# A change to a kernel

A Trainium2 kernel in raw Bass. Each change is traced through the code before it is run; then its result is given, and at the end why.

## The inputs

The reference program's inputs, by name, type and shape:

~~~text
x: float32 [512, 512]
src: int32 [8704]
dst: int32 [8704]
edge_type_4: int32 [8704]
edge_weight: float32 [8704]
L0_gnn_Wqkv: float32 [1536, 512]
L0_gnn_bqkv: float32 [1536]
L0_gnn_Wo: float32 [512, 512]
L0_gnn_bo: float32 [512]
L0_gnn_W1: float32 [512, 512]
L0_gnn_b1: float32 [512]
L0_gnn_g1: float32 [512]
L0_gnn_beta1: float32 [512]
L0_gnn_g2: float32 [512]
L0_gnn_beta2: float32 [512]
L1_gnn_W: float32 [512, 512]
L1_gnn_b: float32 [512]
L2_gnn_self_W: float32 [512, 512]
L2_gnn_self_b: float32 [512]
L2_gnn_rel_W: float32 [4, 512, 512]
L2_gnn_rel_b: float32 [4, 512]
L2_gnn_ln1_w: float32 [512]
L2_gnn_ln1_b: float32 [512]
L2_gnn_W1: float32 [512, 1024]
L2_gnn_b1: float32 [1024]
L2_gnn_W2: float32 [1024, 512]
L2_gnn_b2: float32 [512]
L2_gnn_ln2_w: float32 [512]
L2_gnn_ln2_b: float32 [512]
L3_gnn_Wq: float32 [512, 512]
L3_gnn_Wk: float32 [512, 512]
L3_gnn_Wv: float32 [512, 512]
L3_gnn_Wo: float32 [512, 512]
L3_gnn_ln1_g: float32 [512]
L3_gnn_ln1_b: float32 [512]
L3_gnn_ln2_g: float32 [512]
L3_gnn_ln2_b: float32 [512]
L3_gnn_W1: float32 [512, 256]
L3_gnn_b1: float32 [256]
L3_gnn_W2: float32 [256, 512]
L3_gnn_b2: float32 [512]
~~~

## The kernel

This version passes the check below. Parts that the changes do not touch are left out, as marked.

~~~python
from contextlib import ExitStack
import numpy as np
import concourse.bass as bass
from concourse import mybir
F32, F32R = mybir.dt.float32, mybir.dt.float32r
F16, BF16 = mybir.dt.float16, mybir.dt.bfloat16
I32, U32, I16 = mybir.dt.int32, mybir.dt.uint32, mybir.dt.int16
ALU = mybir.AluOpType
ACT = mybir.ActivationFunctionType
AX_X = mybir.AxisListType.X
P = 128
N = 512
D = 512
T = N // P
K = D // P
# ... lines 16 to 20 left out
HEADS = 8
HD = D // HEADS
ITEMS = HEADS * T
# ... lines 24 to 38 left out
WEIGHTS = ([("w0_q", K, D), ("w0_k", K, D), ("w0_v", K, D), ("w0_o", K, D), ("w0_1", K, D), ("w1", K, D), ("w2_self", K, D)]
# ... lines 40 to 42 left out
W = {name: n for n, (name, _, _) in enumerate(WEIGHTS)}
QUARTERS = [(n, k) for n, (name, ks, _) in enumerate(WEIGHTS) for k in range(ks) if name != "w0_k"]
def psum_plan():
    plan, used = {}, [0] * 8
    def use(name, bank):
        plan[name] = (bank, used[bank])
        used[bank] += 1
    def attention(a):
        for m in range(ITEMS):
            use(("score", a, m), m % 4)
            use(("probT", a, m), 4 + m % 3)
        for p in range(HEADS // 2):
            use(("mix", a, p), 7 if p < 3 else 3)
    def tiles(name, first, n=4):
        for i in range(n):
            use((name, i), first + i % 4)
    for s in range(2):
# ... lines 60 to 66 stand in the diff
    tiles("turn0", 4)
    tiles("countsT", 0)
    tiles("f0", 4)
    tiles("z1", 0)
    tiles("g1", 4)
    tiles("turn1", 0)
    for r in range(4):
        for i in range(4):
            use(("msg", r, i), 4 + i)
    tiles("self2", 0)
    tiles("agg2", 0)
    tiles("turn2", 4)
    tiles("hid2", 0, 8)
    tiles("f2", 4)
# ... lines 81 to 87 stand in the diff
    tiles("hid3", 0, 4)
    tiles("f3", 4)
    return plan
# ... lines 91 to 93 left out
BATCHES = ITEMS // 4
# ... lines 95 to 97 left out
W_LAST = {"w0_q": ("q0", 3), "w0_k": ("k0", 3), "w0_v": ("v0", 3), "w0_o": ("o0", 3), "w0_1": ("f0", 3), "w1": ("g1", 3),
          "w2_self": ("self2", 3), **{f"w2_rel{r}": ("msg", r, 3) for r in range(4)}, "w2_1a": ("hid2", 3), "w2_1b": ("hid2", 7), "w2_2a": ("f2", 3), "w2_2b": ("f2", 3),
          "w3_q": ("q3", 3), "w3_k": ("k3", 3), "w3_v": ("v3", 3), "w3_o": ("o3", 3), "w3_1": ("hid3", 3), "w3_2": ("f3", 3)}
def build(nc, x0, x0t, edges, edge_rows, edge_w, weights, rows_of, cols_of, rel_b, ident_d, iota_d, later_d, out):
# ... lines 102 to 104 left out
    with ExitStack() as ctx:
# ... lines 106 to 118 left out
        bank = [ctx.enter_context(nc.psum_tensor(f"bank{b}", [P, 512], F32)) for b in range(8)]
        ident = sb("ident", [P, P], F32)
        early = region([("iota", [P, 2 * N], F16)], [("call_b", [P, 2, N], I16)])
        iota = early["iota"]
        ident_r = sb("ident_r", [P, P], F32R)
# ... lines 124 to 160 left out
        second = sb("second", [P, 1], F32)
# ... lines 162 to 173 left out
        hidden, rows, whole, counts0, minus, offset = (ab[k] for k in ("hidden", "rows", "whole", "counts0", "minus", "offset"))
# ... lines 175 to 196 left out
        normed = [sem(f"normed{L}") for L in range(10)]
# ... lines 198 to 203 left out
        def wait_freed(eng, name):
            b, n = PLAN[name]
            eng.wait_ge(free[b], n + 1)
        def frees(ins, name):
            ins.then_inc(free[PLAN[name][0]], 1)
            return ins
        def ps(name):
            return bank[PLAN[name][0]]
        def chainer(eng, semaphore):
            count = [0]
            def link(ins):
                count[0] += 1
                ins.then_inc(semaphore, 1)
                eng.wait_ge(semaphore, count[0])
# ... lines 218 to 223 left out
        def _(sp_):
# ... lines 225 to 230 left out
            eng.dma_start(ident[:], ident_d).then_inc(s["ld_ident"], 16)
            eng.wait_ge(s["rows_clear"], 1)
            for n, name in enumerate(("b0_o", "b0_1", "b2_self", "b2_2")):
                eng.dma_start(rows[32 * n:32 * n + 2, :], rows_of[name].to_broadcast([2, D])).then_inc(s["ld_bias"], 16)
# ... lines 235 to 237 left out
            def raw(q):
                n, k = QUARTERS[q]
# ... lines 240 to 248 left out
            eng.dma_start(y[:], weights["w0_k"].rearrange("(k p) n -> p k n", p=P)).then_inc(s["ld_k"], 16)
# ... lines 250 to 256 left out
                eng.wait_ge(scattered[k], 16 * len(range(k, CHUNKS, WINDOW)))
            eng.dma_start(nbias[:], by_tile(bias_dram)).then_inc(s["bias_loaded"], 16)
            eng.wait_ge(s["bias_loaded"], 16)
            eng.dma_start(x[:], x0.rearrange("(i p) d -> p i d", p=P)).then_inc(s["ld_x"], 16)
            for q in range(8, len(QUARTERS)):
                if q == QUARTERS.index((6, 3)):
                    eng.wait_ge(s["cph_ready"], T)
                    eng.wait_ge(s["cpl_ready"], T)
                    load_par(4, "g0_2")
                    eng.wait_ge(s["res_ready"], T)
                    load_par(1, "b1")
                    eng.wait_ge(normed[0], T)
# ... lines 269 to 275 left out
                if q == QUARTERS.index((7, 0)):
# ... lines 277 to 279 left out
            for i in range(T):
                if i < T - 2:
                    eng.wait_ge(normed[9], i + 1)
# ... lines 283 to 287 left out
        def _(pool):
            link = chainer(pool, s["pool_chain"])
            def cast(n):
                name, ks, width = WEIGHTS[n]
                if n >= WSLOTS:
                    before = WEIGHTS[n - WSLOTS][0]
                    wait_full(pool, W_LAST[before])
                pool.dma_start(wh[n % WSLOTS][:, 0:ks, 0:width], weights[name].rearrange("(k p) d -> p k d", p=P)).then_inc(s[f"cast{n % 2}"], 16)
            def low(n, parts=None):
                _, ks, width = WEIGHTS[n]
                if n >= 3:
                    pool.wait_ge(s[f"cast{n % 2}"], 16 * (n // 2 - (0 if n % 2 else 1)))
                for k in range(ks) if parts is None else parts:
                    q = QUARTERS.index((n, k))
                    pool.wait_ge(s[f"ld_w{q % 3}"], 16 * (q // 3 + 1))
                    if n < 3:
                        pool.wait_ge(s["w_high"], q + 1)
                    pool.tensor_tensor(wl[n % WSLOTS][:, k, 0:width], wraw[:, q % 3, 0:width], wh[n % WSLOTS][:, k, 0:width],
                                       ALU.subtract).then_inc(s["w_low"], 1)
            pool.memset(minus[:], -18.0).then_inc(s["centre_set"], 1)
            pool.memset(offset[:], 4736.0).then_inc(s["centre_set"], 1)
# ... lines 309 to 315 stand in the diff
                    pool.wait_ge(s["inverse"], c + 1)
                    pool.tensor_scalar(sp[m % SP][:], sp[m % SP][:], scale[:, c:c + 1], 1.0 if mask is None else mask(i), ALU.mult, ALU.mult)\
# ... lines 318 to 323 stand in the diff
                    pool.tensor_tensor(y[:, i, :], x[:, i, :], par[:, slot, :], ALU.add).then_inc(s["res_ready"], 1)
            pool.wait_ge(s["hot_ready"], 2)
            pool.memset(nbias[:], -8.0 * MASK).then_inc(s["bias_init"], 1)
            pool.wait_ge(s["bias_init"], 1)
            for i in range(T):
                link(pool.affine_select(out=nbias[:, i, :], in_=nbias[:, i, :], pattern=[[-1, N]], compare_op=ALU.not_equal,
                                        fill=0.0, base=P * i, channel_multiplier=1))
            pool.dma_start(by_tile(bias_dram), nbias[:]).then_inc(s["bias_cleared"], 16)
            for f in range(K):
                pool.wait_ge(s["x_high"], f + 1)
                pool.wait_ge(s["hot_ready"], RING + 1 + f)
                pool.tensor_tensor(tl[:, f, :], y[:, f, :], th[:, f, :], ALU.subtract).then_inc(s["x_low"], 1)
            pool.wait_ge(s["bias_cleared"], 16)
            for c in range(CHUNKS):
                if c in LOWS_AT:
                    low(*LOWS_AT[c])
# ... lines 340 to 342 left out
                    pool.wait_ge(scattered[c % WINDOW], 16 * (c // WINDOW))
                pool.indirect_dma_start(out=bias_dram, out_offset=bass.IndirectOffsetOnAxis(ap=cell_at[:, c:c + 1], axis=0),
# ... lines 345 to 361 stand in the diff
            pool.wait_ge(normed[3], T)
            low(8)
            cast(9)
            low(9)
            cast(10)
            low(10)
            cast(11)
            low(11)
            cast(12)
            low(12)
            pool.wait_ge(s["bias3_ready"], T)
            pool.wait_ge(ld_par[4], 32)
            for i in range(T):
                pool.tensor_tensor(y[:, i, :], x[:, i, :], par[:, 4, :], ALU.add).then_inc(s["res_ready"], 1)
            cast(13)
            pool.wait_ge(normed[4], T)
            low(13)
            cast(14)
            low(14)
            cast(15)
            low(15)
            cast(16)
            cast(17)
            pool.wait_ge(normed[6], T)
            low(16)
            low(17)
# ... lines 388 to 396 stand in the diff
        def _(pe):
            def begin(name):
                b, n = PLAN[name]
                if n:
                    pe.wait_ge(free[b], n)
            def finish(mm, name):
                mm.then_inc(full[PLAN[name][0]], 1)
            def bias(name, n):
                begin(name)
                pe.matmul(ps(name)[:], masks[:, n, :], add2[:], start=True, stop=False)
            def half_columns(name, w, count, t, src, ln, late):
                w_ready(w)
                for part in range(2):
                    cut = slice(2 * P * part, 2 * P * (part + 1))
                    turned(t, 2 * part)(0)
                    turned(t, 2 * part + 1)(0)
                    for f in range(count):
                        if part == 0:
                            begin((name, f))
                        for k in range(K):
                            weight_h, weight_l = w_tile(w, f)(k)
# ... lines 418 to 421 left out
                        if part == 1:
                            finish(mm, (name, f))
                        elif f in late:
                            turn(t, src, ln, late[f])
            def product(name, left, right, ks=K, start=True, stop=True, ready=None):
                for k in range(ks):
                    if ready is not None:
                        ready(k)
                    (ah, al), (bh, bl) = left(k), right(k)
                    pe.matmul(ps(name)[:], al, bh, start=start and k == 0, stop=False)
                    pe.matmul(ps(name)[:], ah, bl, start=False, stop=False)
                    mm = pe.matmul(ps(name)[:], ah, bh, start=False, stop=stop and k == ks - 1)
                return mm
            def w_ready(n):
                pe.wait_ge(s["w_low"], QUARTERS.index((n, WEIGHTS[n][1] - 1)) + 1)
            def w_tile(n, c=None):
                def get(k):
                    cut = slice(0, WEIGHTS[n][2]) if c is None else slice(c * P, (c + 1) * P)
                    return wh[n % WSLOTS][:, k, cut], wl[n % WSLOTS][:, k, cut]
                return get
            def t_tile(i=None):
                cut = slice(0, N) if i is None else slice(i * P, (i + 1) * P)
                return lambda k: (th[:, k, cut], tl[:, k, cut])
            def chunk(c, total_c, sweep, slot, names, last):
                pe.wait_ge(s["hot_ready"], total_c)
                for n, name in enumerate(names):
# ... lines 448 to 450 left out
                    if last:
                        finish(mm, name)
                if not last:
                    mm.then_inc(s[f"hot_used{sweep}"], 1)
            def sweep(w, blocks, before, names):
                for name in names:
                    begin(name)
# ... lines 458 to 467 left out
                else:
# ... lines 469 to 471 left out
                    for n, name in enumerate(names):
                        i, kind = n % T, n // T
                        for slot in range(RING - 2, RING):
                            mm = pe.matmul(ps(name)[:], hot[:, slot, 0, i * P:(i + 1) * P], hot[:, slot, 1 + kind, :],
# ... lines 476 to 487 stand in the diff
                    ready(i)
                    begin((name, i))
                    finish(product((name, i), t_tile(i), w_tile(w), ks), (name, i))
            def row_tile(name, i, w, add, ready):
                bias((name, i), add)
                finish(product((name, i), t_tile(i), w_tile(w), K, start=False, ready=ready), (name, i))
            def turn(t, src, ln, i):
                pe.wait_ge(normed[ln], i + 1)
                begin((f"turn{t}", i))
                for f in range(K):
                    mm = pe.transpose(ps((f"turn{t}", i))[:, f * P:(f + 1) * P], src[:, i, f * P:(f + 1) * P], ident[:])
                finish(mm, (f"turn{t}", i))
            def turned(t, i):
# ... lines 501 to 507 stand in the diff
                        if q >= ITEMS // 2:
                            break
                        if q % T == 0:
                            pe.wait_ge(s["q_ready"], first + q // T + 1)
                            pe.wait_ge(s["k_ready"], first + q // T + 1)
                        for part, (left, right) in enumerate(((ql, kh), (qh, kl), (qh, kh))):
                            for m in (2 * q, 2 * q + 1):
                                p, i, e, hd = item(m)
                                rows_ = slice(HD * e, HD * e + HD)
                                if part == 0:
                                    begin(("score", a, m))
                                mm = pe.matmul(ps(("score", a, m))[:], left[rows_, p, i * P:(i + 1) * P], right[rows_, p, :],
                                               start=part == 0, stop=part == 2)
                                if part == 2:
                                    finish(mm, ("score", a, m))
                    for t in range(4 * b - 4, 4 * b):
                        if 0 <= t < ITEMS:
                            pe.wait_ge(s["scaled"], base + t + 1)
                            begin(("probT", a, t))
# ... lines 527 to 532 stand in the diff
                        if j == 0:
                            for t in range(PAIR * p + PAIR - 3, PAIR * p + PAIR):
                                wait_freed(pe, ("probT", a, t))
                            if p == 0:
                                pe.wait_ge(s["v_ready"], v_done)
                            begin(name)
                        for e in range(2):
                            hd = 2 * p + e
                            mm = pe.matmul(ps(name)[HD * e:HD * e + HD, :], v[:, j, hd * HD:(hd + 1) * HD],
                                           probT[:, hd % 4, j, :], start=j == 0, stop=j == T - 1, skip_group_check=True)
                        if j == T - 1:
                            finish(mm, name)
            pe.wait_ge(s["centre_set"], 3)
            before = 0
            for c in range(2):
# ... lines 548 to 557 stand in the diff
            for i in range(T):
                row_tile("o0", i, 3, 0, mixed(0, i))
                if i >= 2:
                    turn(0, h, 0, i - 2)
            for i in range(T):
                begin(("countsT", i))
                pe.wait_ge(s["cpl_ready"], T)
                for j in range(T):
                    target, cut = ps(("countsT", i))[:, j * P:(j + 1) * P], slice(i * P, (i + 1) * P)
                    pe.matmul(target, cpl[:, j, cut], ident_r[:], start=True, stop=False)
                    mm = pe.matmul(target, cph[:, j, cut], ident_r[:], start=False, stop=True)
                finish(mm, ("countsT", i))
            w_ready(4)
# ... lines 571 to 576 left out
            def by_source(names, rowh, rowl, high, low, count, ready):
                for k in range(T):
                    ready(k)
                    for f in range(K):
                        if k == 0:
                            begin(names[f])
                        cut = slice(f * P, (f + 1) * P)
                        pe.matmul(ps(names[f])[:], rowl[:, k, cut], high[:, k, :], start=k == 0, stop=False)
                        pe.matmul(ps(names[f])[:], rowh[:, k, cut], low[:, k, :], start=False, stop=False)
                        mm = pe.matmul(ps(names[f])[:], rowh[:, k, cut], high[:, k, :], start=False, stop=k == T - 1)
                        if k == T - 1:
                            finish(mm, names[f])
            by_source([("z1", f) for f in range(K)], rowh1, rowl1, cph, cpl, 0,
                      lambda k: (pe.wait_ge(s["cpl_ready"], k + 1), pe.wait_ge(s["rowl_ready"], k + 1)))
            w_ready(5)
            for i in range(T):
                begin(("g1", i))
                finish(product(("g1", i), t_tile(i), w_tile(5), ready=(lambda k: wait_freed(pe, ("z1", k))) if i == 0 else None), ("g1", i))
# ... lines 595 to 633 left out
            w_ready(12)
            for f in range(4):
                name = ("hid2", 4 + f)
                begin(name)
                finish(product(name, w_tile(12, f), t_tile()), name)
            def first_half(i):
                name, cut = ("f2", i), slice(i * P, (i + 1) * P)
                bias(name, 3)
                product(name, lambda k: (hidh[:, k, cut], hidl[:, k, cut]), w_tile(13), K, start=False, stop=False,
                        ready=(lambda k: pe.wait_ge(s["hidl_ready"], k + 1)) if i == 0 else None)
            def second_half(i):
                name, cut = ("f2", i), slice(i * P, (i + 1) * P)
                finish(product(name, lambda k: (hidh[:, 4 + k, cut], hidl[:, 4 + k, cut]), w_tile(14), K, start=False,
                               ready=(lambda k: pe.wait_ge(s["hidl_ready"], 4 + k + 1)) if i == 0 else None), name)
            w_ready(13)
            first_half(0)
            first_half(1)
            w_ready(14)
# ... lines 652 to 659 left out
            w_ready(15)
            for i in range(T):
# ... lines 662 to 664 left out
                begin(("v3", i))
                turned(3, i)(0)
                finish(product(("v3", i), t_tile(i), w_tile(15), ready=third_turn if i == 2 else None), ("v3", i))
# ... lines 668 to 675 stand in the diff
                finish(product(("o3", i), t_tile(i), w_tile(18), ready=mixed(3, i)), ("o3", i))
                if i >= 2:
                    turn(4, h, 7, i - 2)
            w_ready(19)
            for part in range(2):
                cut = slice(2 * P * part, 2 * P * (part + 1))
                turned(4, 2 * part)(0)
                turned(4, 2 * part + 1)(0)
                for f in range(2):
                    name = ("hid3", 2 * part + f)
                    begin(name)
                    for k in range(K):
                        weight_h, weight_l = w_tile(19, f)(k)
# ... lines 689 to 692 left out
                    finish(mm, name)
                    if part == 0:
                        turn(4, h, 7, 2 + f)
            w_ready(20)
            pe.wait_ge(s["add2_ready"], 4)
            for i in range(T):
                name, cut = ("f3", i), slice(i * P, (i + 1) * P)
                bias(name, 0)
                finish(product(name, lambda k: (hidh[:, k, cut], hidl[:, k, cut]), w_tile(20), 2, start=False,
                               ready=(lambda k: pe.wait_ge(s["hidl_ready"], 8 + i + k + 1)) if i % 2 == 0 else None), name)
        @block.scalar
        def _(act):
            link = chainer(act, s["act_chain"])
            def load_par(slot, name):
                act.dma_start(par[:, slot, :], rows_of[name].to_broadcast([P, D])).then_inc(ld_par[slot], 16)
            def high(name, dst, semaphore):
                wait_full(act, name)
                act.copy(dst, ps(name)[:]).then_inc(semaphore, 1)
# ... lines 711 to 715 left out
            def deviation(L, i, t):
                c = 4 * L + i
                act.wait_ge(summed[L], i + 1)
                link(act.activation(waste[L > 3][:], t, ACT.Square, bias=neg[:, c:c + 1], accum_out=square[:, c:c + 1]))
                act.activation(std[:, c:c + 1], square[:, c:c + 1], ACT.Sqrt, bias=const[:, 0:1], scale=1 / D).then_inc(dev[L], 1)
            def normalise(L, i):
                c = 4 * L + i
# ... lines 723 to 729 stand in the diff
                    act.activation(sp[m % SP][:], sp[m % SP][:], ACT.Exp, bias=peak[:, c:c + 1], scale=-1.0,
                                   accum_out=total[:, c:c + 1]).then_inc(s["exped"], 1)
                def even_row(t):
                    p, i, e, hd = item(t)
                    if hd >= 4:
                        wait_full(act, ("mix", a, p - 2))
                    wait_full(act, ("probT", a, t))
                    frees(act.copy(probT[:, hd % 4, :, i * P:(i + 1) * P],
                                   ps(("probT", a, t))[:].rearrange("p (j n) -> p j n", j=T)), ("probT", a, t))
                for b in range(BATCHES + 1):
                    if b >= 5 and b % 2:
                        mixed(a, (b - 5) // 2)
                    if b < BATCHES:
                        exponent(4 * b)
                    if b:
                        even_row(4 * b - 4)
                    if b < BATCHES:
                        exponent(4 * b + 1)
                    if b:
                        even_row(4 * b - 2)
# ... lines 750 to 755 stand in the diff
                high(("mix", a, p), th[:, p, :], s["th_ready"])
            act.wait_ge(s["row_keys"], 1)
# ... lines 758 to 762 left out
            for k in range(4):
                cut = slice(k * E // 4, (k + 1) * E // 4)
                act.dma_start(keyb[:, cut], keys_dram[:, cut].to_broadcast([P, E // 4])).then_inc(ld_keys[k], 16)
            def weight_high(q):
                n, k = QUARTERS[q]
# ... lines 768 to 778 left out
            def nearest(source, slot, to):
                link(act.activation(whole[:, slot, :], source, ACT.Identity, bias=const[:, 1:2], scale=1 / BASE))
                act.activation(to, whole[:, slot, :], ACT.Identity, bias=const[:, 2:3]).then_inc(s["hi_ready"], 1)
            for i in range(T):
                wait_full(act, ("counts", 0, i))
                frees(act.copy(packed[:, i, :], ps(("counts", 0, i))[:]), ("counts", 0, i))
# ... lines 785 to 789 left out
            act.wait_ge(s["unpacked"], 8)
            for b in range(8):
                wait_full(act, ("counts", 1, b))
                if b >= 4:
                    act.wait_ge(s["unpacked"], 8 + b - 3)
                nearest(ps(("counts", 1, b))[:], b % 2, packed[:, b % 4, :])
            for f in range(K):
# ... lines 797 to 807 stand in the diff
                act.copy(cph[:, i, :], call_of[i // 2][:, i % 2, :]).then_inc(s["cph_ready"], 1)
            deviation(0, 0, h[:, 0, :])
# ... lines 810 to 814 left out
            for i in range(T):
                wait_full(act, ("countsT", i))
                frees(act.activation(nbias[:, i, :], ps(("countsT", i))[:], ACT.Identity, accum_out=deg[:, 1, i:i + 1]), ("countsT", i))
            for i in range(T):
                wait_freed(act, ("countsT", i))
                act.sem_inc(s["counts_back"], 1)
# ... lines 821 to 884 left out
            for f in range(8):
# ... lines 886 to 888 left out
                frees(act.activation(hidden[:, f % 4, :], ps(("hid2", f))[:], ACT.Gelu, bias=cols[:, 8 + f:9 + f]), ("hid2", f))
# ... lines 890 to 906 left out
            act.wait_ge(s["res_ready"], 2 * T)
            act.dma_start(par[0:2, 4, :], rows_of["b3_2"].to_broadcast([2, D])).then_inc(s["ld_bias"], 16)
# ... lines 909 to 917 stand in the diff
            turned(4, 0)
            deviation(7, 2, h[:, 2, :])
            turned(4, 1)
            deviation(7, 3, h[:, 3, :])
            def half_hidden(part, f):
                name, cut = ("hid3", 2 * part + f), slice(2 * P * part, 2 * P * (part + 1))
                wait_full(act, name)
                frees(act.activation(hidden[:, f, cut], ps(name)[:, 0:2 * P], ACT.Relu, bias=cols[:, 16 + f:17 + f]), name)
# ... lines 926 to 941 left out
        def _(dve):
            link = chainer(dve, s["dve_chain"])
            def low(name, dst, highs, count):
                dve.wait_ge(highs, count)
                frees(dve.tensor_tensor(dst[0], ps(name)[:] if dst[2] is None else dst[2](ps(name)[:]), dst[1], ALU.subtract), name)
            def turned(t, i):
                cut = slice(i * P, (i + 1) * P)
                low((f"turn{t}", i), (tl[:, :, cut], th[:, :, cut], lambda a: a.rearrange("p (f n) -> p f n", f=K)),
                    s["th_ready"], (4, 12, 16, 20, 28)[t] + i + 1)
            def sum_done(L, i):
                c = 4 * L + i
                dve.tensor_scalar(neg[:, c:c + 1], total_z[:, c:c + 1], -1 / D, None, ALU.mult).then_inc(summed[L], 1)
# ... lines 954 to 965 left out
            def affine(L, i, gain, add):
                nm, r = reciprocal_of(L, i)
                link(dve.scalar_tensor_tensor(out=h[:, i, :], in0=h[:, i, :], scalar=nm, in1=par[:, gain, :], op0=ALU.add, op1=ALU.mult))
                dve.scalar_tensor_tensor(out=h[:, i, :], in0=h[:, i, :], scalar=r, in1=par[:, add, :], op0=ALU.mult, op1=ALU.add)\
                    .then_inc(normed[L], 1)
# ... lines 971 to 977 left out
            def shift_of(L, i):
                c = 4 * L + i
                nm, r = reciprocal_of(L, i)
                dve.tensor_tensor(shift[:, c:c + 1], nm, r, ALU.mult).then_inc(shifted[L], 1)
            def standard(L, i):
                nm, r = reciprocal_of(L, i)
                dve.tensor_scalar(x[:, i, :], h[:, i, :], nm, r, ALU.add, ALU.mult).then_inc(normed[L], 1)
            dve.wait_ge(s["ld_edge"], 16)
            link(dve.tensor_copy(ef[:], ei[:]))
            src, dst, typ = ef[:, 0, :], ef[:, 1, :], ef[:, 2, :]
# ... lines 988 to 1001 left out
            def settle(c, group, half):
                dve.wait_ge(s["dups"], group * 2 + (half + 1))
                at = c + 2 * half
                dve.scalar_tensor_tensor(out=cell_at[:, bass.ds(at, 2)], in0=dup[:, bass.ds(at, 2)], scalar=OUT_OF_RANGE,
                                         in1=key[:, bass.ds(at, 2)], op0=ALU.mult, op1=ALU.add).then_inc(s["placed"], 1)
            def build_chunk(j, slot):
                dve.tensor_scalar(hot[:, slot, 0, :], iota[:, 0:N], ef[:, 0, bass.ds(j, 1)], None, ALU.is_equal)
                dve.tensor_scalar(hot[:, slot, 1:3, :].rearrange("p a n -> p (a n)"), iota[:], pair_dst[:, bass.ds(j, 1)],
                                  digit[:, bass.ds(j, 1)], ALU.is_equal, ALU.mult).then_inc(s["hot_ready"], 1)
# ... lines 1011 to 1027 left out
            dve.sem_inc(s["const_ready"], 1)
# ... lines 1029 to 1034 left out
            def bias_rows(raw, rows_, count):
                dve.tensor_copy(add2[rows_, :], raw).then_inc(s["add2_ready"], 1)
                dve.wait_ge(s["add2_ready"], count + 1)
                dve.scalar_tensor_tensor(out=add2[rows_, :], in0=add2[rows_, :].bitcast(F32), scalar=second[rows_, :], in1=raw, op0=ALU.mult,
                                         op1=ALU.add).then_inc(s["add2_ready"], 1)
            def build_masks():
                link(dve.tensor_scalar(masks[:].rearrange("p a n -> p (a n)"), iota[:, 0:4 * P], 0.0, None, ALU.mult))
                for n in range(4):
                    rows_ = slice(32 * n, 32 * n + 2)
                    dve.tensor_scalar(masks[rows_, n, :], iota[rows_, 0:P], 0.0, 1.0, ALU.mult, ALU.add).then_inc(s["masks_ready"], 1)
# ... lines 1045 to 1065 left out
            def rest_of(pair, tile, count):
                dve.wait_ge(s["hi_ready"], count)
                dve.scalar_tensor_tensor(out=counts0[:, pair, 0, tile, :], in0=counts0[:, pair, 1, tile, :], scalar=-BASE,
                                         in1=packed[:, 4 * pair:4 * pair + 4, :][:, tile, :], op0=ALU.mult, op1=ALU.add)\
                    .then_inc(s["unpacked"], 1)
# ... lines 1071 to 1079 left out
            def new_rest(b):
                name = ("counts", 1, b)
                dve.wait_ge(s["hi_ready"], 8 + b + 1)
                frees(dve.scalar_tensor_tensor(out=packed[:, 4 + b % 4, :], in0=packed[:, b % 4, :], scalar=-BASE, in1=ps(name)[:], op0=ALU.mult, op1=ALU.add), name)
            def both_sums(b):
                pair, i = b // 4, b % 4
                dve.scalar_tensor_tensor(out=counts[:, pair, 1, i, :], in0=packed[:, b % 4, :], scalar=2 * MIDDLE, in1=counts0[:, pair, 1, i, :],
                                         op0=ALU.add, op1=ALU.add)
                wait_freed(dve, ("counts", 1, b))
                dve.scalar_tensor_tensor(out=counts[:, pair, 0, i, :], in0=packed[:, 4 + b % 4, :], scalar=2 * MIDDLE, in1=counts0[:, pair, 0, i, :],
                                         op0=ALU.add, op1=ALU.add).then_inc(s["unpacked"], 1)
# ... lines 1091 to 1094 left out
            new_rest(0)
            mark_two(second_left, 1)
            dve.sem_inc(s["dups_done"], 1)
            new_rest(1)
            both_sums(0)
            new_rest(2)
            both_sums(1)
            new_rest(3)
            both_sums(2)
            both_sums(3)
# ... lines 1105 to 1130 stand in the diff
                link(dve.tensor_tensor(to[:], to[:], counts[:, 1, 0, both, :], ALU.add))
                link(dve.tensor_tensor(to[:], to[:], counts[:, 1, 1, both, :], ALU.add))
# ... lines 1133 to 1152 stand in the diff
                    wait_full(dve, name)
                    if m >= SP:
                        wait_full(dve, ("probT", a, m - SP))
                    frees(dve.tensor_tensor_reduce(sp[m % SP][:], ps(name)[:], nbias[:, item(m)[1], :], -HD ** -0.5, 3e38, ALU.add, ALU.min,
                                                   peak[:, c:c + 1]), name)
                def inverse_of(t):
                    c = base + t
                    dve.wait_ge(s["exped"], c + 1)
                    dve.reciprocal(scale[:, c:c + 1], total[:, c:c + 1]).then_inc(s["inverse"], 1)
                def odd_row(t):
                    p, i, e, hd = item(t)
                    if hd >= 4:
                        wait_full(dve, ("mix", a, p - 2))
                    wait_full(dve, ("probT", a, t))
# ... lines 1167 to 1173 stand in the diff
                        if b >= 5 and b % 2:
                            mixed(a, (b - 5) // 2)
                        peak_of(4 * b + 1)
                    if b:
                        odd_row(4 * b - 3)
                    if b < BATCHES:
                        inverse_of(4 * b)
                        peak_of(4 * b + 2)
                        inverse_of(4 * b + 1)
                    if b:
                        odd_row(4 * b - 1)
# ... lines 1185 to 1190 stand in the diff
                mixed(a, 3)
            def mixed(a, p):
                base = 0 if a == 0 else 24
                low(("mix", a, p), (tl[:, p, :], th[:, p, :], None), s["th_ready"], base + p + 1)
# ... lines 1195 to 1201 stand in the diff
            dve.wait_ge(ld_par[2], 16)
            dve.wait_ge(ld_par[3], 16)
# ... lines 1204 to 1225 left out
            def scaled_low(i):
                dve.wait_ge(s["rowh_ready"], i + 1)
                dve.scalar_tensor_tensor(out=rowl1[:, i, :], in0=x[:, i, :], scalar=deg[:, 3, i:i + 1], in1=rowh1[:, i, :],
                                         op0=ALU.mult, op1=ALU.subtract).then_inc(s["rowl_ready"], 1)
# ... lines 1230 to 1245 left out
            def message_add(r, i):
                name = ("msg", r, i)
                wait_full(dve, name)
                dve.tensor_tensor(ps(name)[:], ps(name)[:], rel_add[:, r, :], ALU.add).then_inc(s["msg_added"], 1)
            def message_low(r, i):
# ... lines 1251 to 1253 left out
                dve.sem_inc(s["msgl_ready"], 1)
# ... lines 1255 to 1302 left out
            def mask_and_log(i):
                dve.wait_ge(s["log_ready"], i + 1)
                dve.scalar_tensor_tensor(out=nbias[:, i, :], in0=y[:, i, :], scalar=8.0, in1=nbias[:, i, :], op0=ALU.mult,
                                         op1=ALU.add).then_inc(s["bias3_ready"], 1)
# ... lines 1307 to 1330 left out
            def hid_low(f, count):
                dve.wait_ge(s["hidh_ready"], count)
                dve.tensor_tensor(hidl[:, f, :], hidden[:, f % 4, :], hidh[:, f, :], ALU.subtract).then_inc(s["hidl_ready"], 1)
# ... lines 1334 to 1352 left out
            def value_rows(i):
                wait_full(dve, ("v3", i))
                frees(dve.tensor_copy(v[:, i, :], ps(("v3", i))[:]), ("v3", i))
                wait_freed(dve, ("v3", i))
                dve.sem_inc(s["v_ready"], 1)
# ... lines 1358 to 1362 left out
            dve.wait_ge(s["ld_bias"], 80)
            wait_full(dve, ("f2", T - 1))
# ... lines 1365 to 1373 stand in the diff
            centre(7, 1, ("o3", 1), x[:, 1, :])
            affine(7, 0, 2, 3)
# ... lines 1376 to 1382 left out
            def half_low(part, f):
                cut = slice(2 * P * part, 2 * P * (part + 1))
                dve.wait_ge(s["hidh_ready"], 8 + 2 * part + f + 1)
                dve.tensor_tensor(hidl[:, f, cut], hidden[:, f, cut], hidh[:, f, cut], ALU.subtract).then_inc(s["hidl_ready"], 1)
# ... lines 1387 to 1403 left out
            for i in (T - 2, T - 1):
                nm, r = reciprocal_of(9, i)
                dve.tensor_scalar(x[:, i, :], h[:, i, :], nm, r, ALU.add, ALU.mult).then_inc(s["end_normed"], 1)
# ... lines 1407 to 1455 left out
~~~

## The check

Each version is built for the chip and then run in the instruction-level simulator with its race detector on. The run must end, and the outputs must be finite and agree with the reference within bounds. A version can fail by a data race, a semaphore race, a deadlock, NaN or inf, wrong values, a read of memory that it has not written, or a refusal by the build. The simulator fills memory that was never written with NaN and refuses most reads of bytes that still belong to an earlier tile. The race detector takes semaphore waits and drains, with what follows from them, as order. Queue order serves between TensorE's matmuls and transposes, except in the row-tile case below; on another engine it does not order a compute instruction's write after an earlier compute instruction's read, whatever the distance. It also counts as data races, when nothing orders them, two engines on one PSUM bank and 32-partition quadrant, reads included; two matmuls from different row tiles of one tiling mode into one bank and quadrant; and two Pool instructions in which different Q7 cores both read or both write the same 16 partitions, the cores being counted from each operand's start partition. A wait on an engine's compute instruction covers its earlier compute instructions. Most reads of SBUF or PSUM bytes last written under another tensor's name are refused, padding included.

## Change 1, to the kernel above

~~~diff
--- before.py
+++ after.py
@@ -60,7 +60,8 @@
         for b in range(8):
             use(("counts", s, b), b)
     tiles("q0", 0)
-    tiles("k0", 4)
+    for f in range(K):
+        use(("k0", f), 7 if f else 4)
     tiles("v0", 0)
     attention(0)
     tiles("o0", 0)
@@ -81,7 +82,8 @@
     tiles("turn3", 0)
     tiles("v3", 4)
     tiles("q3", 0)
-    tiles("k3", 4)
+    for f in range(K):
+        use(("k3", f), 7 if f else 4)
     attention(3)
     tiles("o3", 0)
     tiles("turn4", 4)
@@ -309,7 +311,7 @@
             pool.wait_ge(s["centre_set"], 2)
             pool.memset(offset[0:4, :], 4768.0).then_inc(s["centre_set"], 1)
             pool.memset(rows[:], 0.0).then_inc(s["rows_clear"], 1)
-            def scale_rows(a, base, mask, work):
+            def scale_rows(a, base, mask, work, asked):
                 for m in range(ITEMS):
                     p, i, e, hd = item(m)
                     c = base + m
@@ -318,6 +320,8 @@
                         .then_inc(s["scaled"], 1)
                     if m in work:
                         low(*work[m])
+                    if m == 11:
+                        cast(asked)
             def next_residual(a, slot):
                 wait_full(pool, ("score", a, ITEMS - 1))
                 for i in range(T):
@@ -345,17 +349,15 @@
                                         in_=ewn[:, c:c + 1], in_offset=None,
                                         bounds_check=CELLS - 1, oob_is_err=False).then_inc(scattered[c % WINDOW], 16)
             cast(3)
-            pool.wait_ge(s["call_summed"], 2)
-            low(3)
-            cast(4)
             cast(5)
-            scale_rows(0, 0, None, {4 + 3 * j: (n, [f]) for j, (n, f) in enumerate((n, f) for n in (4, 5) for f in range(K))})
+            scale_rows(0, 0, None, {6 + 3 * j: (n, [f]) for j, (n, f) in enumerate((n, f) for n in (3, 4) for f in range(K))}, 4)
             pool.wait_ge(s["ld_x"], 16)
             pool.wait_ge(ld_par[1], 16)
             next_residual(0, 1)
             cast(6)
             cast(7)
             pool.wait_ge(normed[2], T)
+            low(5)
             low(6)
             low(7)
             cast(8)
@@ -388,9 +390,8 @@
             cast(18)
             low(18)
             cast(19)
-            cast(20)
             scale_rows(3, ITEMS, lambda i: deg[:, 4, i:i + 1],
-                       {4 + 3 * j: (n, [f]) for j, (n, f) in enumerate([(19, 0), (19, 1), (19, 2), (19, 3), (20, 0), (20, 1)])})
+                       {4 + 3 * j: (n, [f]) for j, (n, f) in enumerate([(19, 0), (19, 1), (19, 2), (19, 3), (20, 0), (20, 1)])}, 20)
             pool.wait_ge(ld_par[1], 48)
             next_residual(3, 1)
         @block.tensor
@@ -476,12 +477,14 @@
                                            start=False, stop=slot == RING - 1, skip_group_check=True)
                         finish(mm, name)
             def columns(name, w, ready, ks=K, n=K):
-                if w != W["w0_k"]:
-                    w_ready(w)
+                w_ready(w)
                 ready(0)
                 for f in range(n):
                     begin((name, f))
                     finish(product((name, f), w_tile(w, f), t_tile(), ks), (name, f))
+            def key_column(name, w, f):
+                begin((name, f))
+                finish(product((name, f), w_tile(w, f), t_tile()), (name, f))
             def rows(name, w, ready, ks=K):
                 w_ready(w)
                 for i in range(T):
@@ -501,7 +504,7 @@
                 return lambda k: wait_freed(pe, (f"turn{t}", i)) if k == 0 else None
             def mixed(a, i):
                 return lambda k: wait_freed(pe, ("mix", a, k)) if i == 0 else None
-            def attention(a, base):
+            def attention(a, base, keys, w):
                 first, v_done = 4 * (a // 3), 4 * (a // 3 + 1)
                 for b in range(BATCHES + 2):
                     for q in (2 * b, 2 * b + 1):
@@ -527,6 +530,8 @@
                             for j in range(T):
                                 mm = pe.transpose(ps(("probT", a, t))[:, j * P:(j + 1) * P], sp[t % SP][:, j * P:(j + 1) * P], ident[:])
                             finish(mm, ("probT", a, t))
+                    if b < K - 1:
+                        key_column(keys, w, b + 1)
                     quarters = [(p, j) for p in range(HEADS // 2) for j in range(T) if min(2 * p + 3 + j // 2, BATCHES + 1) == b]
                     for p, j in quarters:
                         name = ("mix", a, p)
@@ -548,10 +553,11 @@
                 sweep(1 + c, CBLOCKS[c], before, [("counts", c, b) for b in range(8)])
                 before += CBLOCKS[c] * RING
             columns("q0", 0, lambda i: pe.wait_ge(s["x_low"], K))
-            columns("k0", 1, lambda i: pe.wait_ge(s["k_low"], K))
+            pe.wait_ge(s["k_low"], K)
+            key_column("k0", 1, 0)
             rows("v0", 2, lambda i: None)
             pe.wait_ge(s["ld_ident"], 16)
-            attention(0, 0)
+            attention(0, 0, "k0", 1)
             pe.wait_ge(s["add2_ready"], 2)
             pe.wait_ge(s["masks_ready"], 4)
             w_ready(3)
@@ -668,8 +674,9 @@
                 if i == 0:
                     turn(3, x, 6, 2)
             columns("q3", 16, lambda i: None)
-            columns("k3", 17, lambda i: None)
-            attention(3, ITEMS)
+            w_ready(17)
+            key_column("k3", 17, 0)
+            attention(3, ITEMS, "k3", 17)
             w_ready(18)
             for i in range(T):
                 begin(("o3", i))
@@ -723,7 +730,7 @@
                 act.wait_ge(shifted[L], i + 1)
                 act.activation(x[:, i, :], h[:, i, :], ACT.Identity, bias=shift[:, c:c + 1], scale=rstd[:, c:c + 1]).then_inc(normed[L], 1)
                 act.wait_ge(normed[L], i + 1)
-            def attention(a, base):
+            def attention(a, base, key_high):
                 def exponent(m):
                     wait_freed(act, ("score", a, m))
                     c = base + m
@@ -750,6 +757,8 @@
                     if b < BATCHES:
                         exponent(4 * b + 2)
                         exponent(4 * b + 3)
+                    if b < K - 1:
+                        key_high(b + 1)
                 for p in range(2, HEADS // 2):
                     mixed(a, p)
             def mixed(a, p):
@@ -797,11 +806,13 @@
                 wait_full(act, ("q0", f))
                 act.activation(qh[:, f, :], ps(("q0", f))[:], ACT.Identity, bias=cols[:, f:f + 1]).then_inc(s["q_high"], 1)
             act.wait_ge(s["hi_ready"], 16)
-            act.wait_ge(s["add2_ready"], 2)
-            for f in range(K):
+            def first_key_high(f):
+                if f == 1:
+                    act.wait_ge(s["add2_ready"], 2)
                 wait_full(act, ("k0", f))
                 act.activation(kh[:, f, :], ps(("k0", f))[:], ACT.Identity, bias=cols[:, 4 + f:5 + f]).then_inc(s["k_high2"], 1)
-            attention(0, 0)
+            first_key_high(0)
+            attention(0, 0, first_key_high)
             roots_next()
             act.wait_ge(s["call_summed"], T)
             for i in range(T):
@@ -909,9 +920,10 @@
             turned(3, 3)
             for f in range(K):
                 high(("q3", f), qh[:, f, :], s["q_high"])
-            for f in range(K):
+            def key_high(f):
                 high(("k3", f), kh[:, f, :], s["k_high2"])
-            attention(3, ITEMS)
+            key_high(0)
+            attention(3, ITEMS, key_high)
             roots_next()
             deviation(7, 0, h[:, 0, :])
             deviation(7, 1, h[:, 1, :])
@@ -1105,26 +1117,6 @@
             for f in range(K):
                 dve.wait_ge(s["k_high"], f + 1)
                 dve.tensor_tensor(wl[1][:, f, :], y[:, f, :], wh[1][:, f, :], ALU.subtract).then_inc(s["k_low"], 1)
-            new_rest(4)
-            both_sums(4)
-            build_masks()
-            dve.wait_ge(s["ld_ident"], 16)
-            link(dve.tensor_reduce(second[:], ident[:, 1::32], AX_X, ALU.add))
-            link(dve.tensor_scalar(second[:], second[:], -1.0, None, ALU.mult))
-            new_rest(5)
-            both_sums(5)
-            dve.wait_ge(s["ld_bias"], 64)
-            bias_rows(rows[:], slice(0, P), 0)
-            for b in (6, 7):
-                new_rest(b)
-                both_sums(b)
-            link(dve.tensor_copy(ident_r[:], ident[:]))
-            def part_low(name, f, dst, top, add, highs, done):
-                dve.wait_ge(highs, f + 1 if name[-1] == "0" else K + f + 1)
-                frees(dve.scalar_tensor_tensor(out=dst[:, f, :], in0=ps((name, f))[:], scalar=add, in1=top[:, f, :], op0=ALU.add,
-                                               op1=ALU.subtract), (name, f))
-                wait_freed(dve, (name, f))
-                dve.sem_inc(done, 1)
             def call_sum(half):
                 both, to = slice(2 * half, 2 * half + 2), call_of[half]
                 link(dve.tensor_tensor(to[:], counts[:, 0, 0, both, :], counts[:, 0, 1, both, :], ALU.add))
@@ -1133,20 +1125,39 @@
                 for i in (2 * half, 2 * half + 1):
                     cut = slice(i * P, (i + 1) * P)
                     dve.tensor_tensor(to[:, i % 2, cut], to[:, i % 2, cut], ident[:], ALU.add).then_inc(s["call_summed"], 1)
-            dve.wait_ge(s["unpacked"], 16)
-            call_sum(1)
+            def part_low(name, f, dst, top, add, highs, done):
+                dve.wait_ge(highs, f + 1 if name[-1] == "0" else K + f + 1)
+                frees(dve.scalar_tensor_tensor(out=dst[:, f, :], in0=ps((name, f))[:], scalar=add, in1=top[:, f, :], op0=ALU.add,
+                                               op1=ALU.subtract), (name, f))
+                wait_freed(dve, (name, f))
+                dve.sem_inc(done, 1)
+            new_rest(4)
             dve.wait_ge(s["ld_cols"], 16)
             for f in range(K):
                 part_low("q0", f, ql, qh, cols[:, f:f + 1], s["q_high"], s["q_ready"])
-            for f in range(K):
+            def first_key_low(f):
                 part_low("k0", f, kl, kh, cols[:, 4 + f:5 + f], s["k_high2"], s["k_ready"])
+            both_sums(4)
+            new_rest(5)
+            both_sums(5)
+            first_key_low(0)
+            for b in (6, 7):
+                new_rest(b)
+                both_sums(b)
+            build_masks()
+            dve.wait_ge(s["ld_ident"], 16)
+            link(dve.tensor_reduce(second[:], ident[:, 1::32], AX_X, ALU.add))
+            link(dve.tensor_scalar(second[:], second[:], -1.0, None, ALU.mult))
+            link(dve.tensor_copy(ident_r[:], ident[:]))
+            dve.wait_ge(s["ld_bias"], 64)
+            bias_rows(rows[:], slice(0, P), 0)
             dve.wait_ge(ld_par[0], 16)
             for i in range(T):
                 wait_full(dve, ("v0", i))
                 frees(dve.tensor_tensor(v[:, i, :], ps(("v0", i))[:], par[:, 0, :], ALU.add), ("v0", i))
                 wait_freed(dve, ("v0", i))
                 dve.sem_inc(s["v_ready"], 1)
-            def attention(a, base):
+            def attention(a, base, key_low):
                 dve.wait_ge(s["bias_loaded" if a == 0 else "bias3_ready"], 16 if a == 0 else T)
                 def peak_of(m):
                     name, c = ("score", a, m), base + m
@@ -1167,7 +1178,7 @@
                     frees(dve.tensor_copy(probT[:, hd % 4, :, i * P:(i + 1) * P],
                                           ps(("probT", a, t))[:].rearrange("p (j n) -> p j n", j=T)), ("probT", a, t))
                 for b in range(BATCHES + 1):
-                    if b:
+                    if b >= K:
                         inverse_of(4 * b - 1)
                     if b < BATCHES:
                         peak_of(4 * b)
@@ -1185,6 +1196,9 @@
                     if b < BATCHES:
                         peak_of(4 * b + 3)
                         inverse_of(4 * b + 2)
+                    if b < K - 1:
+                        inverse_of(4 * b + 3)
+                        key_low(b + 1)
                 mixed(a, 2)
                 if a == 0:
                     call_sum(0)
@@ -1195,7 +1209,12 @@
             def call_low(i):
                 dve.wait_ge(s["cph_ready"], i + 1)
                 dve.tensor_tensor(cpl[:, i, :], call_of[i // 2][:, i % 2, :], cph[:, i, :], ALU.subtract).then_inc(s["cpl_ready"], 1)
-            attention(0, 0)
+            def first_keys_low(f):
+                if f == 2:
+                    dve.wait_ge(s["unpacked"], 16)
+                    call_sum(1)
+                first_key_low(f)
+            attention(0, 0, first_keys_low)
             call_low(0)
             call_low(1)
             dve.wait_ge(s["ld_x"], 16)
@@ -1365,9 +1384,10 @@
             bias_rows(par[0:2, 4, :], slice(0, 2), 2)
             for f in range(K):
                 part_low("q3", f, ql, qh, 0.0, s["q_high"], s["q_ready"])
-            for f in range(K):
+            def key_low(f):
                 part_low("k3", f, kl, kh, 0.0, s["k_high2"], s["k_ready"])
-            attention(3, ITEMS)
+            key_low(0)
+            attention(3, ITEMS, key_low)
             dve.wait_ge(ld_par[2], 48)
             dve.wait_ge(ld_par[3], 48)
             centre(7, 0, ("o3", 0), x[:, 0, :])
~~~

### Trace

1. Hunks in order, without judgement.
 - `psum_plan`: `k0` and `k3` move from banks 4..7 to banks 4,7,7,7.
 - Pool `scale_rows`: new argument `asked`, with `cast(asked)` after m == 11.
 - Pool stream: `wait_ge(call_summed, 2)`, `low(3)` and `cast(4)` leave their place. The order becomes `cast(3)`, `cast(5)`, `scale_rows(...)` with low parts of 3 and 4 and `cast(4)` inside. `low(5)` moves after `cast(7)`. For attention 3, `cast(20)` moves inside. Touched: `wh`, `wl`, `wraw`, `cast0`, `cast1`, `w_low`.
 - PE: `columns` always calls `w_ready`. `key_column` is added, one column before attention and three in trips b = 0, 1, 2.
 - ACT: `key_high(b + 1)` goes inside attention, and the `add2_ready` wait moves to f == 1.
 - DVE: preparation is reordered, key lows go inside attention, `call_sum(1)` goes into f == 2, and `inverse_of` is rearranged.

2. PSUM plan. Bank 7 is now used by `counts` 1/7, then `k0` 1, 2, 3, then `mix` 0, 1, 2. PE issues `key_column` at b = 0, 1, 2. `mix` 0 first begins where `min(2 * p + 3 + j // 2, ...)` equals b, so at b = 3. The order matches the plan. Bank 4 holds `k0` 0 and then `probT` 0, 3, 6; PE issues them in that order. Attention 3 is alike: `v3` on bank 7, then `k3` 1..3, then the mixes. Each `begin` waits for the previous user's `free`. Closed.

3. Can the new key columns deadlock? Trip b = 0: PE does scores 0..3, which need `k_ready` 1, given by `first_key_low(0)` before attention. It then issues column 1 on bank 7, freed by `new_rest(7)`. ACT does exponents 0..3 and `key_high(1)`. DVE does peaks 0..3, inverses 0..3, then `key_low(1)`, giving `k_ready` 2. PE asks for 2 at q = 4, which is b = 2. Trip b = 2: column 3 needs bank 7 freed by `key_low(2)` at the end of DVE trip 1. The transposes before it need `scaled` 8, and Pool has inverses 0..7 by then. The last demand is q = 12 at b = 6 for `k_ready` 4, given at DVE trip 2. No cycle.

4. Inverse counts. Trips 0, 1, 2 end with `inverse_of(4 * b + 3)`, covering 3, 7, 11. The head call `if b >= K` covers 15 at b = 4, through 31 at b = 8. Every t appears once and in rising order, so Pool's `s["inverse"], c + 1` matches.

5. `cast(4)` at m == 11 waits `wait_full` on `("k0", 3)`, if slot reuse is three as `wl[1]` and `wh[1]` for `w0_k` suggest. Column 3 follows transposes t = 4..7, which need `scaled` 8. Pool has passed m = 11, so they are met. For attention 3, `cast(20)` waits `("k3", 3)` at the same place, and `low(20)` starts at m = 16. No cycle.

6. Overwrite of `th` and `tl` while columns 1..3 still read them: `mixed(a, p)` writes `th[:, p, :]` after `wait_full` or `low` of mix p. The mix matmuls are issued after the key matmuls; the Trainium skill's tensor-engine page states that matmuls start and complete in program order. Closed.

7. DVE preparation. `part_low("q0", ...)` now runs after `new_rest(4)` and before `both_sums(4)`. ACT's q highs follow `nearest` for b = 7, which asks `unpacked` 12, given by `both_sums(3)`. No cycle. Does `ql`, or `kh[:, 0]` written before `add2_ready` 2, share bytes with `counts0`, `packed` or `rows`? The region lines are left out, so this is not decided. `call_sum(1)` still follows `build_masks`, whose `iota` shares the `early` region with `call_b`, and `s["unpacked"], 16` is awaited.

8. Cast semaphores. `cast(n)` increments `s[f"cast{n % 2}"]` by 16. `low(n)` for n >= 3 waits `16 * (n // 2 - (0 if n % 2 else 1))`.
 - n = 3: `cast1` >= 16.
 - n = 5: `cast1` >= 32.
 - n = 7: `cast1` >= 48.
 - n = 4: `cast0` >= 16.
 Before the change the stream was `cast(3)`, `low(3)`, `cast(4)`, `cast(5)`. The wait of `low(3)` on `cast1` >= 16 stood before `cast(5)` was issued, so only `cast(3)` could meet it.

9. After the change `cast(3)` and `cast(5)` are issued one after the other, both on `cast1`. Does anything between them wait for `cast(3)`? `cast(5)` first runs `wait_full(pool, W_LAST[before])`, which is `("v0", 3)` if slots number three. `v0` is a product of `w_tile(2)` and `t_tile`, neither of which depends on `cast(3)`. No other line stands between. The removed `call_summed` wait is a DVE count and did not cover the DMA either; the removed `low(3)` did.

10. Does the first `low(3, [0])`, at m = 6, see one meaning of `cast1` >= 16? The two DMAs can be in flight together, each adding 16 in single steps from 16 engines. The Trainium skill's DMA page says that DMAs through one queue are not ordered in their completion, and that when two in flight share one semaphore a wait for the first's count can pass on the second's early increments. It calls for one semaphore per in-flight slot. The value 16 can come from any mix of the two casts. Passing m = 0..5 waits on `inverse` and issues `tensor_scalar`; none of those waits names `cast1`. Time makes completion likely but is not order. The wait can thus be met by different increments, and `low(3)` reads `wh[3 % WSLOTS]` behind it.

11. The same fault may appear a second time. `cast(6)`, `cast(7)`, `wait_ge(normed[2], T)`, `low(5)`: `cast1` >= 32 is now asked with `cast(7)` already issued. `cast(7)` waits on the last use of weight 4, not on `cast(5)`. Formerly `low(5)` stood in `scale_rows`, before `cast(7)`. Does PE need `cast(5)` before then? `w_ready(5)` waits on `w_low` of weight 5, which comes only from `low(5)`.

12. Even casts: `cast(4)` at m = 11, `low(4)` at m = 18, 21, 24, 27, then `cast(6)`. One in flight at a time. In attention 3, `cast(18)`, `low(18)`, `cast(19)`, then `cast(20)`: `cast0` has 8 casts complete before 20, and `low(20)` asks 144 = 9 * 16. Clean.

13. Ranking. Steps 2 to 6 close. The hidden region layout in step 7 stays open. The fault of steps 9 and 10 follows from the printed order and is met first: two casts outstanding on `cast1` with a wait for only the first 16. The possible repeat at `low(5)` is second. The counts are reachable, so no hang follows, and the likely simulated values would be right. The forecast is that the race detector reports a semaphore race on `cast1` at `low(3)`.

Verdict before the run: it fails with a semaphore race (chance of passing: 12 in 100).

### Result

The version failed with a semaphore race.

~~~text
SemaphoreRace: Pool (I-635) waits for semaphore $128 cast1 >= 16, which can be met by Pool (I-617) (incremented it to 16) and also by Pool (I-619) (incremented it to 32): on hardware the wait may pass after either.
~~~

## Trying a fix

Steps 9 and 10 found it: I-617 is `cast(3)`, I-619 `cast(5)`, and I-635 the wait of `low(3)` for `cast1 >= 16`. A wait between the casts orders them. `low(5)` also moves before `cast(7)`, still outside `scale_rows`.

~~~diff
--- before.py
+++ after.py
@@ -350,4 +350,5 @@
                                         bounds_check=CELLS - 1, oob_is_err=False).then_inc(scattered[c % WINDOW], 16)
             cast(3)
+            pool.wait_ge(s["cast1"], 16)
             cast(5)
             scale_rows(0, 0, None, {6 + 3 * j: (n, [f]) for j, (n, f) in enumerate((n, f) for n in (3, 4) for f in range(K))}, 4)
@@ -355,8 +356,8 @@
             pool.wait_ge(ld_par[1], 16)
             next_residual(0, 1)
+            low(5)
             cast(6)
             cast(7)
             pool.wait_ge(normed[2], T)
-            low(5)
             low(6)
             low(7)
~~~

Each `cast1` DMA is now issued only after the previous one's full count, and no count changes. The earlier `low(5)` likely spares a deadlock: SP's loads before `(6, 3)` seem to need it, and `load_par(4, "g0_2")` follows them, ahead of `normed[2]`. The new wait cannot close a cycle. The main risk is the removed `call_summed` wait or the moved DVE preparation, if left-out regions share bytes. Chance of passing: 66 in 100.

The patched version passed the check.

The pass confirms that the two edits together close the reported race on `cast1`; no run tested either alone, and the patched version was not run on a chip. The patch cures the fault. It gives up the overlap of `cast(3)` with `cast(5)` and the change's place for `low(5)` after `cast(7)`. Issuing `cast(5)` after the last `low(3)` part, at m = 15, with `low(5)` still before `cast(7)`, should also order the counts; no run tested it. The deadlock in the forecast rests on left-out lines.

## Why change 1 failed

The rule is the Trainium skill's, on its DMA page: two DMAs in flight on one semaphore can fill each other's count. Before the change, the wait in `low(3)` closed the first count before `cast(5)` was issued. A chip is exposed too, since `low(3)` may read `wh` before `cast(3)` has landed.

A second fault is likely, but no run showed it. `wraw` has three slots (`q % 3`), so SP's arrival at `(6, 3)` probably needs `low(5)`. In the failing version that waits for `normed[2]`, which may need `load_par(4, "g0_2")` from that very place. The slot waits and the lines that raise `normed[2]` are left out.

The trace in hindsight. The real cause was reached. Steps 8 to 10 decided it, and their counts hold. Step 13's "no hang follows" weighed only the cast counts; no step followed the SP loader's three raw slots past the moved `low(5)`, and its deciding lines are left out. Steps 5 and 9 assumed three weight slots. Step 7's open doubt on region sharing and the key-column order are likely settled for the simulator, since the patched version keeps those lines.

To carry over. When a consumer's wait is moved later past another DMA on the same semaphore, check every count that some wait asks for: each DMA beyond that count must be ordered after that wait, or after the increments that it counts. Also follow any loader that reuses slots freed by the moved consumer.
